# A change to a kernel

A Trainium2 kernel in Tile. Each change is traced through the code before it is run; then its result is given, and at the end why.

## The inputs

From the reference program:

~~~python
kernel_name = 'mk_conv_seq_d4_conv_nhwc256_015a15'
~~~

The reference program's inputs, by name, type and shape:

~~~text
x: float32 [4, 64, 256, 256]
L0_conv_z: float32 [1, 256, 33]
L0_conv_Xw1: float32 [33, 64]
L0_conv_Xb1: float32 [64]
L0_conv_Xw2: float32 [64, 64]
L0_conv_Xb2: float32 [64]
L0_conv_Xw3: float32 [64, 64]
L0_conv_Xb3: float32 [64]
L0_conv_Xwo: float32 [64, 64]
L0_conv_Xfreq: float32 [1, 64]
L0_conv_Yw1: float32 [33, 64]
L0_conv_Yb1: float32 [64]
L0_conv_Yw2: float32 [64, 64]
L0_conv_Yb2: float32 [64]
L0_conv_Yw3: float32 [64, 64]
L0_conv_Yb3: float32 [64]
L0_conv_Ywo: float32 [64, 64]
L0_conv_Yfreq: float32 [1, 64]
L0_conv_bias: float32 [64]
L1_conv_z: float32 [1, 256, 33]
L1_conv_Xw1: float32 [33, 64]
L1_conv_Xb1: float32 [64]
L1_conv_Xw2: float32 [64, 64]
L1_conv_Xb2: float32 [64]
L1_conv_Xw3: float32 [64, 64]
L1_conv_Xb3: float32 [64]
L1_conv_Xwo: float32 [64, 64]
L1_conv_Xfreq: float32 [1, 64]
L1_conv_Yw1: float32 [33, 64]
L1_conv_Yb1: float32 [64]
L1_conv_Yw2: float32 [64, 64]
L1_conv_Yb2: float32 [64]
L1_conv_Yw3: float32 [64, 64]
L1_conv_Yb3: float32 [64]
L1_conv_Ywo: float32 [64, 64]
L1_conv_Yfreq: float32 [1, 64]
L1_conv_bias: float32 [64]
L2_conv_v: float32 [2, 1, 1, 256, 256]
L2_conv_conv_w: float32 [2, 64, 64]
L2_conv_tau: float32 [2, 1, 1, 256, 256]
L3_conv_z: float32 [1, 256, 33]
L3_conv_Xw1: float32 [33, 64]
L3_conv_Xb1: float32 [64]
L3_conv_Xw2: float32 [64, 64]
L3_conv_Xb2: float32 [64]
L3_conv_Xw3: float32 [64, 64]
L3_conv_Xb3: float32 [64]
L3_conv_Xwo: float32 [64, 64]
L3_conv_Xfreq: float32 [1, 64]
L3_conv_Yw1: float32 [33, 64]
L3_conv_Yb1: float32 [64]
L3_conv_Yw2: float32 [64, 64]
L3_conv_Yb2: float32 [64]
L3_conv_Yw3: float32 [64, 64]
L3_conv_Yb3: float32 [64]
L3_conv_Ywo: float32 [64, 64]
L3_conv_Yfreq: float32 [1, 64]
L3_conv_bias: float32 [64]
~~~

## The kernel

This version passes the check below.

~~~python
import math
import numpy as np
import concourse.bass as bass
import concourse.tile as tile
from concourse import mybir
from concourse._compat import with_exitstack
F32 = mybir.dt.float32
F32R = mybir.dt.float32r
AF = mybir.ActivationFunctionType
ALU = mybir.AluOpType
PSUM = bass.MemoryType.PSUM
DRAM = bass.MemoryType.DRAM
B, C, S, EMB, ORD = 4, 64, 256, 33, 64
P = 128
ROW = S + P
GT = 4
BUFS = {"res": 1, "y": 3, "co": 2}
INV_2PI = float(np.float32(1.0 / (2.0 * math.pi)))
MAGIC = float(1.5 * 2.0**23)
C1 = 6.28125
C2 = 2028.0 / 2.0**20
C3 = float(np.float32(2.0 * math.pi - C1 - C2))
PI_IN = float(np.nextafter(np.float32(math.pi), np.float32(0)))
def ap(t, offset, dims):
    return bass.AP(tensor=t.tensor, offset=t.offset + offset, ap=dims)
@with_exitstack
def conv_seq_kernel(ctx, tc, x, fz, fw, bias, decay, haar, haar_row, factors, vt, taut, wmix, out):
    nc = tc.nc
    const = ctx.enter_context(tc.tile_pool(name="const", bufs=1))
    dram = ctx.enter_context(tc.tile_pool(name="dram", bufs=1, space=DRAM))
    zpool = ctx.enter_context(tc.tile_pool(name="zpool", bufs=1))
    tp = ctx.enter_context(tc.tile_pool(name="toep", bufs=5))
    io = ctx.enter_context(tc.tile_pool(name="io", bufs=2))
    mx = ctx.enter_context(tc.tile_pool(name="mx", bufs=2))
    psm = ctx.enter_context(tc.tile_pool(name="psm", bufs=4, space=PSUM))
    psx = ctx.enter_context(tc.tile_pool(name="psx", bufs=2, space=PSUM))
    hbt = const.tile([P, P], F32, name="hbt")
    hb = const.tile([P, P], F32R, name="hb")
    hbr = const.tile([P, P], F32R, name="hbr")
    hrow = const.tile([P, 2, P], F32, name="hrow")
    hsinv, ident = hrow[:, 0, :], hrow[:, 1, :]
    wb = const.tile([P, 2, P], F32, name="wb")
    bsb = const.tile([P, 3, C], F32, name="bsb")
    z = zpool.tile([P, 2, S, C], F32, name="z")
    sd = zpool.tile([P, 8, 2, 2, P], F32, name="sd")
    keep = [dram.tile([C, P, 2, 2, P], F32, name=f"keep{b}") for b in range(B)]
    coef = [dram.tile([2, C, P, S], F32, name=f"coef{b}") for b in range(B)]
    scales = dram.tile([S // 4 // GT, P, 2, GT, 16], F32, name="scales")
    pads = [dram.tile([C, 2, ROW], F32, name=f"pad{layer}") for layer in range(3)]
    late = dram.tile([B, C, P, 2, S], F32, name="late")
    room = z.rearrange("p h r c -> p (h r c)")
    free = [0]
    def part(n, parts=P):
        free[0] += n
        return room[:parts, free[0] - n : free[0]]
    dsb = part(S + 1)
    def filters(layer, queue):
        fz_sb, fw_sb = part(S + P, EMB), part(3 * P + 4)
        par = 3 * P
        st = {}
        def load():
            nc.sync.dma_start(fz_sb, fz[layer])
            queue.dma_start(fw_sb, fw[layer])
        def begin(n):
            ps = bank(f"fp{layer}_{n}").rearrange("p m s -> p (m s)")[:, :S]
            if n == 0:
                nc.tensor.matmul(ps, fz_sb[:, S:], fz_sb[:, :S], start=True, stop=True)
            else:
                nc.tensor.matmul(ps, fw_sb[:, (n - 1) * P : n * P], st["h"], start=True, stop=True)
            u, k = st["u"], st["k"] = part(S), part(S)
            nc.vector.tensor_scalar(
                u, ps, fw_sb[:, par + n : par + n + 1], fw_sb[:, par + 3 : par + 4], ALU.add, ALU.mult
            )
            nc.vector.tensor_scalar(k, u, INV_2PI, MAGIC, ALU.mult, ALU.add)
            nc.vector.tensor_scalar(k, k, -MAGIC, None, ALU.add)
        def finish(n):
            u, k, h = st["u"], st["k"], part(S)
            for c in (C1, C2, C3):
                nc.vector.scalar_tensor_tensor(u, k, -c, u, ALU.mult, ALU.add)
            nc.vector.tensor_scalar(u, u, PI_IN, -PI_IN, ALU.min, ALU.max)
            nc.scalar.activation(h, u, AF.Sin)
            st["h"] = h
        def end():
            ps = bank(f"fo{layer}").rearrange("p m s -> p (m s)")[:, :S]
            nc.tensor.matmul(ps, fw_sb[:, 2 * P : 3 * P], st["h"], start=True, stop=True)
            f = part(ROW)
            nc.vector.memset(f[:, S:], 0.0)
            nc.vector.scalar_tensor_tensor(f[:, :S], ps, dsb[:, S:], dsb[:, :S], ALU.mult, ALU.mult)
            for axis, queue in enumerate((nc.scalar, nc.sync)):
                queue.dma_start(pads[layer][:, axis, :], f[axis * C : (axis + 1) * C])
            st["f"] = f
        def warm(n):
            ps = psx.tile([P, 2, S], F32, name=f"warm{layer}", tag="mix")
            for i in range(n):
                nc.tensor.matmul(ps[:, i % 2, :], st["f"][:, :P], st["f"][:, :S], start=True, stop=True)
        steps = [(lambda n=n, do=do: do(n)) for n in range(3) for do in (begin, finish)]
        return [load, *steps, end, warm]
    def constants():
        signs = part(P)
        nc.sync.dma_start(hbt, haar[0])
        nc.sync.dma_start(signs, haar[1])
        nc.sync.dma_start(hrow, haar_row)
        nc.vector.memset(wb, 0.0)
        for r in range(2):
            nc.sync.dma_start(wb[r * C : (r + 1) * C, r, :], wmix)
        nc.scalar.copy(hb, signs)
        nc.scalar.copy(hbr, hbt)
    def tables():
        free[0] = S + 1
        vts, fac = (part(2 * 16 * S // 4).rearrange("p (i g k) -> p i g k", i=2, k=16) for _ in range(2))
        def load():
            nc.sync.dma_start(vts[:, 0], vt)
            nc.sync.dma_start(vts[:, 1], taut)
            nc.sync.dma_start(fac, factors)
        def scale(i):
            nc.vector.tensor_mul(vts[:, i], vts[:, i], fac[:, i])
            nc.sync.dma_start(
                scales[:, :, i].rearrange("n p g j -> p n (g j)"), vts[:, i].rearrange("p (n g) j -> p n (g j)", g=GT)
            )
        return [load, lambda: scale(0), lambda: scale(1)]
    def toeplitz(layer, c, name):
        t = tp.tile([P, 2, S], F32, name=name, tag="toep")
        nc.sync.dma_start(t, ap(pads[layer], c * 2 * ROW, [[1, P], [ROW, 2], [1, S]]))
        return t
    def bank(name):
        return psm.tile([P, 2, S], F32, name=name, tag="mm")
    def contract(ps, src, t):
        for m in range(2):
            nc.tensor.matmul(ps[:, m, :], src[:, 0, m * P : (m + 1) * P], t[:, ::-1], start=True, stop=False)
            nc.tensor.matmul(ps[:, m, P:], src[:, 1, m * P : (m + 1) * P], t[:, : P - 1 : -1], start=False, stop=True)
    def first(b, st, key, layer, new):
        def run(c):
            s = st[c]
            ps = bank(f"p{new}_{b}_{c}")
            contract(ps, s[key], s[layer][:, 0, :])
            a = io.tile([P, 2, S], F32, name=f"{new}_{b}_{c}", tag="mid")
            nc.scalar.copy(a, ps)
            s[new] = a
        return run
    def second(b, st, key, layer, res, new, tag, ahead=None):
        def run(c):
            s = st[c]
            if ahead is not None:
                s[ahead] = toeplitz(ahead, c, f"t{ahead}_{b}_{c}")
            ps = bank(f"p{new}_{b}_{c}")
            contract(ps, s[key], s[layer][:, 1, :])
            y = io.tile([P, 2, S], F32, name=f"{new}_{b}_{c}", tag=tag, bufs=BUFS[tag])
            nc.vector.scalar_tensor_tensor(y, s[res], bsb[:, layer, c : c + 1], ps, ALU.mult, ALU.add)
            s[new] = y
        return run
    def butterfly(b):
        d = mx.tile([P, 2, C], F32, name=f"bfly_{b}", tag="mag")
        nc.vector.tensor_sub(d, z[:, :, 0, :], z[:, :, 1, :])
        nc.vector.tensor_add(z[:, :, 0, :], z[:, :, 0, :], z[:, :, 1, :])
        nc.vector.tensor_copy(z[:, :, 1, :], d)
    events = []
    def at(tick, place, run, unit):
        events.append((tick, place, len(events), run, unit))
    def stream(stages, ticks):
        for unit, tick in enumerate(ticks):
            for s, stage in enumerate(stages):
                if stage is not None:
                    at(tick + s, -s, stage, unit)
    def convolutions(b, ticks, in_parts=(), border=None):
        st = {}
        def after(tick, n):
            return tick if border is None or tick < border or n < C // 4 - 2 else border + 3 * (tick - border)
        def load(c):
            xt = io.tile([P, 2, S], F32, name=f"x_{b}_{c}", tag="in", bufs=3)
            nc.sync.dma_start(xt, x[b, c].rearrange("(k p) w -> p k w", p=P))
            st[c] = {"x": xt, 0: toeplitz(0, c, f"t0_{b}_{c}")}
        last_second = second(b, st, "a1", 1, "y0", "y1", "res")
        def pairs(c):
            last_second(c)
            v = st.pop(c)["y1"].rearrange("p k (w e) -> p k w e", e=2)
            t = sd[:, c % 8]
            nc.vector.tensor_add(t[:, :, 0, :], v[:, :, :, 0], v[:, :, :, 1])
            nc.vector.tensor_sub(t[:, :, 1, :], v[:, :, :, 0], v[:, :, :, 1])
            nc.scalar.dma_start(keep[b][c], t)
        def levels(steps):
            def run(n):
                t = sd[:, n % 2 * 4 : n % 2 * 4 + 4]
                for step in steps:
                    v = t[:, :, :, 0, :].rearrange("p c k (w e) -> p (c k) w e", e=2 * step)
                    even, odd = v[:, :, :, 0], v[:, :, :, step]
                    nc.vector.tensor_sub(odd, even, odd)
                    nc.vector.scalar_tensor_tensor(even, even, 2.0, odd, ALU.mult, ALU.subtract)
            return run
        parts = {}
        def split(c):
            w = parts[c] = mx.tile([P, 2, 2, S], F32R, name=f"sp_{b}_{c}", tag="sp", bufs=1)
            t = sd[:, c % 8].rearrange("p k e w -> p k (e w)")
            nc.scalar.copy(w[:, 0], t)
            nc.vector.tensor_tensor(w[:, 1], t, w[:, 0].bitcast(F32), ALU.subtract)
        def down(c):
            ps = bank(f"pz_{b}_{c}")
            flat = "p k w -> p (k w)"
            if c in in_parts:
                for i in range(2):
                    nc.tensor.matmul(
                        ps.rearrange(flat), hbr, parts[c][:, i].rearrange(flat), start=(i == 0), stop=(i == 1)
                    )
            else:
                nc.tensor.matmul(
                    ps.rearrange(flat), hbt, sd[:, c % 8].rearrange("p k e w -> p (k e w)"), start=True, stop=True
                )
            t = io.tile([P, 2, S], F32, name=f"co_{b}_{c}", tag="co", bufs=BUFS["co"])
            nc.scalar.copy(t, ps)
            nc.sync.dma_start(coef[b][:, c].rearrange("k p w -> p k w"), t)
        stream(
            [load, first(b, st, "x", 0, "a0"), second(b, st, "a0", 0, "x", "y0", "y", ahead=1), first(b, st, "y0", 1, "a1"), pairs],
            ticks,
        )
        for n in range(C // 4):
            end = ticks[4 * n + 3] + 4
            for s, steps in enumerate([(1,), (2, 4), (8, 16, 32, 64)]):
                at(after(end + 1 + s, n), 1, levels(steps), n)
            for j in range(4):
                if 4 * n + j in in_parts:
                    at(after(end + 3 + j, n), 2, split, 4 * n + j)
                at(after(end + 4 + j, n), 2, down, 4 * n + j)
        return after(ticks[-1] + 11, C // 4 - 1)
    def mixing(b, start, n_act):
        st = {}
        def load(g):
            f = mx.tile([P, 2, S], F32, name=f"f_{b}_{g}", tag="f", bufs=3)
            nc.sync.dma_start(f, coef[b].rearrange("k c p w -> (k c) p w")[:, 2 * g : 2 * g + 2])
            st[g] = {"f": f}
            if g % GT == 0:
                t = mx.tile([P, 2, GT, 16], F32, name=f"vt_{b}_{g}", tag="vt")
                nc.sync.dma_start(t, scales[g // GT])
                st["vt", g // GT] = t
        def scale(g, i):
            return st["vt", g // GT][:, i, g % GT, :]
        def over(g, i, n):
            return scale(g, i)[:, :n].unsqueeze(2).to_broadcast([P, n, C])
        def mix(g):
            f = st[g]["f"]
            ps = psx.tile([P, 2, 2, S], F32, name=f"px_{b}_{g}", tag="mix")
            for q in range(2):
                for h in range(2):
                    nc.tensor.matmul(
                        ps[:, h, q, :],
                        f[:, q, h * P : (h + 1) * P],
                        wb.rearrange("p r n -> p (r n)"),
                        start=True,
                        stop=True,
                    )
            if g == 0:
                one, two = ps[:, :, 0, :P], ps[:, :, 0, P:]
                d = mx.tile([P, 2, P], F32, name=f"d_{b}", tag="mag")
                nc.vector.tensor_copy(d, two)
                nc.vector.tensor_sub(two, one, d)
                nc.vector.tensor_add(one, one, d)
            f4 = mx.tile([P, 16, C], F32, name=f"f4_{b}_{g}", tag="f4")
            px = ps.rearrange("p h q (r i o) -> p (h q r i) o", r=2, i=2)
            n = 16 - n_act
            nc.vector.tensor_tensor(f4[:, :n], px[:, :n], over(g, 0, n), ALU.mult)
            for j in range(n, 16):
                nc.scalar.mul(f4[:, j], px[:, j], scale(g, 0)[:, j : j + 1])
            st[g]["f4"] = f4
        def shrink(g):
            f4 = st[g]["f4"]
            mag = mx.tile([P, 16, C], F32, name=f"mag_{b}_{g}", tag="mag")
            nc.scalar.activation(mag, f4, AF.Abs)
            nc.scalar.activation(f4, f4, AF.Sign)
            nc.vector.tensor_sub(mag, mag, over(g, 1, 16))
            st[g]["mag"] = mag
        def signed(g):
            mag = st[g]["mag"]
            nc.vector.scalar_tensor_tensor(mag, mag, 0.0, st[g]["f4"], ALU.max, ALU.mult)
        def add(g):
            parts = st.pop(g)["mag"].rearrange("p (h r i) o -> p h r i o", h=2, i=2)
            nc.vector.tensor_add(z[:, :, 4 * g : 4 * g + 4, :], parts[:, :, :, 0, :], parts[:, :, :, 1, :])
        for g in range(S // 4):
            at(start + g - 2, 0, load, g)
            for s, stage in enumerate([mix, shrink, signed, add]):
                at(start + g + s, -1 - s, stage, g)
    def inverse(b, start, put_off):
        st = {}
        def fetch(c):
            if c == 0:
                butterfly(b)
            r = mx.tile([P, 2, 2, P], F32, name=f"r_{b}_{c}", tag="f", bufs=3)
            nc.sync.dma_start(r, keep[b][c])
            a = mx.tile([P, 2, 2, P], F32, name=f"zc_{b}_{c}", tag="mag")
            nc.scalar.copy(a, z[:, :, :, c].rearrange("p h (i k) -> p h k i", k=2))
            st[c] = {"r": r, "z": a}
        def rows(c):
            a = st[c]["z"]
            ps = psm.tile([P, 2, 2, P], F32, name=f"pw_{b}_{c}", tag="mm")
            for m in range(2):
                nc.tensor.matmul(ps[:, m, 0, :], a[:, 0, m, :], hsinv, start=True, stop=True)
                nc.tensor.transpose(ps[:, m, 1, :], a[:, 1, m, :], ident)
            w = mx.tile([P, 2, 2, 2, P], F32R, name=f"w_{b}_{c}", tag="f4")
            nc.scalar.copy(w[:, 0], ps)
            nc.vector.tensor_tensor(w[:, 1], ps, w[:, 0].bitcast(F32), ALU.subtract)
            st[c]["w"] = w
            if c not in put_off:
                st[c][2] = toeplitz(2, c, f"t2_{b}_{c}")
        def cols(c):
            ps = psm.tile([P, 2, 2, P], F32, name=f"pu_{b}_{c}", tag="mm")
            flat = "p m e w -> p (m e w)"
            for i in range(2):
                nc.tensor.matmul(
                    ps.rearrange(flat), hb, st[c]["w"][:, i].rearrange(flat), start=(i == 0), stop=(i == 1)
                )
            t = io.tile([P, 2, 2, P], F32, name=f"t_{b}_{c}", tag="res", bufs=BUFS["res"])
            nc.vector.scalar_tensor_tensor(t, st[c]["r"], 0.5, ps, ALU.mult, ALU.add)
            u = io.tile([P, 2, S], F32, name=f"u_{b}_{c}", tag="y", bufs=BUFS["y"])
            v = u.rearrange("p m (w e) -> p m w e", e=2)
            nc.vector.tensor_add(v[:, :, :, 0], t[:, :, 0, :], t[:, :, 1, :])
            nc.vector.tensor_sub(v[:, :, :, 1], t[:, :, 0, :], t[:, :, 1, :])
            st[c]["u"] = u
        ends = last(b, st, nc.scalar)
        for c in range(C):
            at(start + c, -1, fetch, c)
            at(start + c + 1, -9, rows, c)
            at(start + c + 2, -8, cols, c)
            if c in put_off:
                at(start + c + 3, -5, lambda c: nc.scalar.dma_start(late[b, c], st.pop(c)["u"]), c)
            else:
                for s, stage in enumerate(ends):
                    at(start + c + 3 + s, s - 7, stage, c)
    def last(b, st, queue):
        return [
            first(b, st, "u", 2, "a3"),
            second(b, st, "a3", 2, "u", "y3", "co"),
            lambda c: queue.dma_start(out[b, c].rearrange("(k p) w -> p k w", p=P), st.pop(c)["y3"]),
        ]
    def convolution(which, ticks):
        for (b, c), tick in zip(which, ticks):
            st = {}
            def load(c, b=b, st=st):
                u = io.tile([P, 2, S], F32, name=f"v_{b}_{c}", tag="in", bufs=3)
                nc.sync.dma_start(u, late[b, c])
                st[c] = {"u": u, 2: toeplitz(2, c, f"t2_{b}_{c}")}
            for s, stage in enumerate([load, *last(b, st, nc.sync)]):
                at(tick + s, -s, stage, c)
    def spread(begin, end, n=C):
        return [begin + i * (end - begin - 1) // (n - 1) for i in range(n)]
    put_off = [c for c in range(C) if c % 5 in (2, 4)]
    one, two, three = filters(0, nc.scalar), filters(1, nc.scalar), filters(2, nc.sync)
    one[0]()
    nc.sync.dma_start(dsb, decay)
    two[0]()
    nc.sync.dma_start(bsb, ap(bias, 0, [[0, P], [C, 3], [1, C]]))
    for do in (one[1], one[2], two[1], one[3], one[4], two[2], one[5], one[6], two[3], one[7], *two[4:7]):
        do()
    one[8](6)
    two[7]()
    two[8](9)
    for tick, do in enumerate([constants, None, None, *three[:-1], *tables()], 4):
        if do is not None:
            at(tick, 3, lambda unit, do=do: do(), 0)
    groups = S // 4
    ready = convolutions(0, range(C), in_parts=range(C))
    ahead = C
    start = ready + 3
    for b in range(B):
        mixing(b, start, 12 if b + 1 < B else 8)
        end = start + groups + 3
        if b + 1 < B:
            ready = convolutions(b + 1, spread(ahead, end + 2), in_parts=range(0, C, 2 if b == 0 else 1), border=end)
        else:
            convolution(
                [(i, c) for i in range(B - 1) for c in sorted(put_off)], spread(start - 2, end + 2, (B - 1) * len(put_off))
            )
        inverse(b, end, put_off if b + 1 < B else ())
        start = max(end + C, ready + 3)
        ahead = start - 3
    for _, _, _, stage, unit in sorted(events, key=lambda e: e[:3]):
        stage(unit)
def _haar_order():
    down = np.zeros((P, 2), np.int64)
    for q in range(2):
        down[0, q] = q
        n = 1
        while n < P:
            down[n : 2 * n, q] = 2 * n + q * n + np.arange(n)
            n *= 2
    local = np.zeros(P, np.int64)
    n = 1
    while n < P:
        length = P // n
        local[length // 2 :: length] = n + np.arange(n)
        n *= 2
    along = np.concatenate([local, P + np.arange(P)])
    return down.reshape(-1), along, local
def _haar_local():
    h = np.zeros((P, P))
    h[0] = 1.0 / 16.0
    n = 1
    while n < P:
        length = P // n
        for i in range(n):
            h[n + i, i * length : i * length + length // 2] = length**-0.5
            h[n + i, i * length + length // 2 : (i + 1) * length] = -(length**-0.5)
        n *= 2
    return h.astype(np.float32)
def _decay():
    t = np.linspace(0.0, 1.0, S)
    deltas = np.linspace(math.log(0.01) / 1.5, math.log(0.01) / 0.3, C)
    d = np.exp(-t[None, :] * np.abs(deltas)[:, None]).astype(np.float32)[:, ::-1]
    scale = np.repeat(np.array([1.0 / (2 * S), 1.0], np.float32), C)
    return np.concatenate([np.tile(d, (2, 1)), scale[:, None]], axis=1)
def kernel(**inputs):
    import concourse.bacc as _bacc
    from concourse.bass_utils import run_bass_kernel_spmd as _run
    g = {k: np.asarray(v) for k, v in inputs.items()}
    def lay(a):
        return np.ascontiguousarray(a)
    layers = ("L0", "L1", "L3")
    fz, fw = [], []
    for n in layers:
        fz.append(np.concatenate([g[f"{n}_conv_z"][0, ::-1].T, g[f"{n}_conv_Xw1"], g[f"{n}_conv_Yw1"]], axis=1))
        w = np.zeros((2, ORD, 3 * P + 4), np.float32)
        for i, a in enumerate("XY"):
            for k, name in enumerate(("w2", "w3", "wo")):
                w[i, :, k * P + i * ORD : k * P + (i + 1) * ORD] = g[f"{n}_conv_{a}{name}"]
            for k, name in enumerate(("b1", "b2", "b3", "freq")):
                w[i, :, 3 * P + k] = g[f"{n}_conv_{a}{name}"].reshape(ORD)
        fw.append(w.reshape(P, 3 * P + 4))
    down, along, level = _haar_order()
    def coefficients(a):
        a = a.reshape(2, S, S)[:, down][:, :, along]
        return lay(a.reshape(2, S // 4, 4, 2, P).transpose(4, 1, 3, 2, 0).reshape(P, S // 4, 16))
    local = _haar_local()
    half = (local * np.where(np.arange(P) == 0, math.sqrt(2.0), 1.0)[:, None]).astype(np.float32)
    scaled = (half * np.float32(math.sqrt(0.5)))[level]
    rows = np.repeat(np.abs(local).max(axis=1), 2).reshape(1, S // 4, 1, 4, 1)
    signs = np.sign(local)
    factors = np.stack(
        [
            (rows**power * np.stack([first, np.full(P, second)], axis=1).reshape(P, 1, 2, 1, 1) * np.ones((1, 2))).reshape(
                P, S // 4, 16
            )
            for power, first, second in ((2, np.abs(scaled).max(axis=1), 0.5), (1, np.ones(P), math.sqrt(0.5)))
        ],
        axis=1,
    ).astype(np.float32)
    arrays = {
        "x": lay(g["x"]),
        "fz": lay(np.stack(fz)),
        "fw": lay(np.stack(fw)),
        "bias": lay(np.stack([g[f"{n}_conv_bias"] for n in layers])),
        "decay": _decay(),
        "haar": lay(np.stack([signs.T, signs])),
        "haar_row": lay(np.stack([scaled, np.eye(P, dtype=np.float32)], axis=1)),
        "factors": lay(factors),
        "vt": coefficients(g["L2_conv_v"]),
        "taut": coefficients(g["L2_conv_tau"]),
        "wmix": lay(g["L2_conv_conv_w"].transpose(2, 0, 1).reshape(C, 2 * C)),
    }
    nc = _bacc.Bacc("TRN2", target_bir_lowering=False, num_devices=1)
    args = [
        nc.dram_tensor(f"in_{n}", a.shape, mybir.dt.from_np(a.dtype), kind="ExternalInput").ap()
        for n, a in arrays.items()
    ]
    args.append(nc.dram_tensor("out_y", (B, C, S, S), F32, kind="ExternalOutput").ap())
    with tile.TileContext(nc) as tc:
        conv_seq_kernel(tc, *args)
    r = _run(nc, [{f"in_{n}": a for n, a in arrays.items()}], core_ids=[0])
    return r.results[0]["out_y"]
~~~

## The check

Each version is built for the chip and then run in the instruction-level simulator with its race detector on. The run must end, and the outputs must be finite and agree with the reference within bounds. A version can fail by a data race, a semaphore race, a deadlock, NaN or inf, wrong values, a read of memory that it has not written, or a refusal by the build. The simulator fills memory that was never written with NaN and refuses most reads of bytes that still belong to an earlier tile. Tile gives a tile its slot at its first write; tiles of one tag take their slots in the order in which the code first writes them, while other ready work may be reordered; a deadlock over slots is found when the kernel is built.

## Change 1, to the kernel above

~~~diff
--- before.py
+++ after.py
@@ -14,6 +14,7 @@
 P = 128
 ROW = S + P
 GT = 4
+EARLY = 8
 BUFS = {"res": 1, "y": 3, "co": 2}
 INV_2PI = float(np.float32(1.0 / (2.0 * math.pi)))
 MAGIC = float(1.5 * 2.0**23)
@@ -34,7 +35,6 @@
     mx = ctx.enter_context(tc.tile_pool(name="mx", bufs=2))
     psm = ctx.enter_context(tc.tile_pool(name="psm", bufs=4, space=PSUM))
     psx = ctx.enter_context(tc.tile_pool(name="psx", bufs=2, space=PSUM))
-    hbt = const.tile([P, P], F32, name="hbt")
     hb = const.tile([P, P], F32R, name="hb")
     hbr = const.tile([P, P], F32R, name="hbr")
     hrow = const.tile([P, 2, P], F32, name="hrow")
@@ -96,7 +96,7 @@
         steps = [(lambda n=n, do=do: do(n)) for n in range(3) for do in (begin, finish)]
         return [load, *steps, end, warm]
     def constants():
-        signs = part(P)
+        signs, hbt = part(P), part(P)
         nc.sync.dma_start(hbt, haar[0])
         nc.sync.dma_start(signs, haar[1])
         nc.sync.dma_start(hrow, haar_row)
@@ -161,10 +161,14 @@
             for s, stage in enumerate(stages):
                 if stage is not None:
                     at(tick + s, -s, stage, unit)
-    def convolutions(b, ticks, in_parts=(), border=None):
+    def convolutions(b, ticks, borders=()):
         st = {}
         def after(tick, n):
-            return tick if border is None or tick < border or n < C // 4 - 2 else border + 3 * (tick - border)
+            for border in borders:
+                left = sum(t < border + 2 for t in ticks) // 4
+                if left - 2 <= n < left and tick >= border:
+                    return border + 3 * (tick - border)
+            return tick
         def load(c):
             xt = io.tile([P, 2, S], F32, name=f"x_{b}_{c}", tag="in", bufs=3)
             nc.sync.dma_start(xt, x[b, c].rearrange("(k p) w -> p k w", p=P))
@@ -195,15 +199,8 @@
         def down(c):
             ps = bank(f"pz_{b}_{c}")
             flat = "p k w -> p (k w)"
-            if c in in_parts:
-                for i in range(2):
-                    nc.tensor.matmul(
-                        ps.rearrange(flat), hbr, parts[c][:, i].rearrange(flat), start=(i == 0), stop=(i == 1)
-                    )
-            else:
-                nc.tensor.matmul(
-                    ps.rearrange(flat), hbt, sd[:, c % 8].rearrange("p k e w -> p (k e w)"), start=True, stop=True
-                )
+            for i in range(2):
+                nc.tensor.matmul(ps.rearrange(flat), hbr, parts[c][:, i].rearrange(flat), start=(i == 0), stop=(i == 1))
             t = io.tile([P, 2, S], F32, name=f"co_{b}_{c}", tag="co", bufs=BUFS["co"])
             nc.scalar.copy(t, ps)
             nc.sync.dma_start(coef[b][:, c].rearrange("k p w -> p k w"), t)
@@ -216,8 +213,7 @@
             for s, steps in enumerate([(1,), (2, 4), (8, 16, 32, 64)]):
                 at(after(end + 1 + s, n), 1, levels(steps), n)
             for j in range(4):
-                if 4 * n + j in in_parts:
-                    at(after(end + 3 + j, n), 2, split, 4 * n + j)
+                at(after(end + 3 + j, n), 2, split, 4 * n + j)
                 at(after(end + 4 + j, n), 2, down, 4 * n + j)
         return after(ticks[-1] + 11, C // 4 - 1)
     def mixing(b, start, n_act):
@@ -339,7 +335,8 @@
                 at(tick + s, -s, stage, c)
     def spread(begin, end, n=C):
         return [begin + i * (end - begin - 1) // (n - 1) for i in range(n)]
-    put_off = [c for c in range(C) if c % 5 in (2, 4)]
+    put_off = [[c for c in range(C) if c % 5 in (2, 4)]] * 2 + [range(2, C, 3), ()]
+    deferred = [(b, c) for b in range(B) for c in put_off[b]]
     one, two, three = filters(0, nc.scalar), filters(1, nc.scalar), filters(2, nc.sync)
     one[0]()
     nc.sync.dma_start(dsb, decay)
@@ -354,21 +351,32 @@
         if do is not None:
             at(tick, 3, lambda unit, do=do: do(), 0)
     groups = S // 4
-    ready = convolutions(0, range(C), in_parts=range(C))
-    ahead = C
-    start = ready + 3
+    ready = [convolutions(0, range(C))]
+    begin = C
+    start = ready[0] + 3
+    ends, ahead = [], []
     for b in range(B):
-        mixing(b, start, 12 if b + 1 < B else 8)
-        end = start + groups + 3
+        ends.append(start + groups + 3)
+        mixing(b, start, 12 if b + 1 < B else 7)
+        if b == 0:
+            ahead = spread(begin, ends[0] + 2)
+            ready.append(convolutions(1, ahead, borders=ends))
+        elif b == 1:
+            ahead = spread(begin, ends[1] + 2, C + EARLY)
+            ready.append(convolutions(2, ahead[:C]))
+            ahead = ahead[C:]
+        elif b == 2:
+            more = spread(begin, ends[2] + 2, C - EARLY)
+            ready.append(convolutions(3, ahead + more, borders=ends[1:]))
+            gaps = sorted(set(range(begin, ends[2] + 2)) - set(more))
+            convolution(deferred[: len(gaps)], gaps)
+            deferred = deferred[len(gaps) :]
+        else:
+            convolution(deferred, spread(start - 2, ends[3] + 2, len(deferred)))
+        inverse(b, ends[b], put_off[b])
         if b + 1 < B:
-            ready = convolutions(b + 1, spread(ahead, end + 2), in_parts=range(0, C, 2 if b == 0 else 1), border=end)
-        else:
-            convolution(
-                [(i, c) for i in range(B - 1) for c in sorted(put_off)], spread(start - 2, end + 2, (B - 1) * len(put_off))
-            )
-        inverse(b, end, put_off if b + 1 < B else ())
-        start = max(end + C, ready + 3)
-        ahead = start - 3
+            start = max(ends[b] + C, ready[b + 1] + 3)
+            begin = start - 3
     for _, _, _, stage, unit in sorted(events, key=lambda e: e[:3]):
         stage(unit)
 def _haar_order():
~~~

### Trace

1. The diff, in order.
 - `EARLY = 8` is new.
 - `hbt` leaves `const` and becomes a `part(P)` view of `z`.
 - `convolutions` takes `borders`; `after` stretches the ticks of up to two groups per border.
 - `down` always does two F32R matmuls with `hbr`. `split` (tag `sp`, bufs 1) runs for every c.
 - `put_off` is now one list per batch, and `deferred` lists the (b, c) pairs.
 - The main loop gets new ticks for batches 2 and 3 and places deferred convolutions in gaps. Order changes on the tags `toep`, `in`, `mid`, `y`, `res`, `co`, `mm`, and on the eight `sd` slots.

2. `hbt`. Is it written before its read? `nc.sync.dma_start(hbt, haar[0])` precedes `nc.scalar.copy(hbr, hbt)` in `constants`, at tick 4. The first `down` is at tick 3+4+4 = 11. Parts use 257 + 3·3460 + 256 = 10893 of the 32768 floats of `z`. Mixing writes `z` much later. No other line reads `hbt` now.

3. Operands of `down`. `hbr` is F32R and `parts[c]` is F32R, 512 columns, one 2 KiB bank, start then stop. This is the form batch 0 already used, and its operands stay in SBUF with the output in PSUM. Legal.

4. Ticks. Batch 0: 0..63, ready 74, start 77, `ends[0]` = 77+64+3 = 144. Batch 1: `spread(64, 146)` gives 64 + i·81//63, ending 139 (c=59), 141, 142, 143, 145. Its ready is 144+3·12 = 180. Next start = max(208, 183) = 208, begin 205, `ends[1]` = 275.
 Batch 2 and the early part of batch 3: `spread(205, 277, 72)` = 205 + i·71//71 = 205+i. Batch 2 loads at 205..268 and batch 3's c=0..7 at 269..276, with no hole.
 Then start = 339, begin 336, `ends[2]` = 406; `more` = 336 + i·71//55, up to 407.

5. `sd` slots. Does `pairs` overwrite a slot that `split`, which runs before `down`, still has to read? Within unit ticks, `down(c)` is at ticks[4n+3]+8+j and `pairs(c+8)` at one tick later. At the batch 2/3 seam: `down(56)` at 272, batch 3 `pairs(0)` at 273; `down(60)` at 276, `pairs(4)` at 277. Batch 3 groups 0 and 1 are stretched: downs at 290..299 and 302..311, while `pairs(8)` comes at 340. Last groups: `down(52)` at 404, `pairs(60)` at 407. Data order holds.

6. `sp` with one slot. Batch 2 splits end at 278, batch 3's begin at 287; group 13's end at 406, group 14's begin at 412. Within a tick `down(j)` was appended before `split(j+1)`. No overlap.

7. `late`. The 16 gap convolutions take batch 0 entries at ticks from 336, written by 210. Batch 2 entries are written by 471 and read from about tick 468+34·70//54 = 512. Each read follows its write in code order.

8. `toep` at the new seam. At tick 277 `rows(1)` wants a sixth tile: T2(0), T0(6), T0(7), T1(4), T1(5) are live. Is that a deadlock? T1(4) is freed by the matmuls of `pairs(4)`, which do not need T2(1), so the DMA only waits for them. This tag alone makes no cycle.

9. `y` (3 slots) and `res` (1 slot) at the same seam, with `inverse(1, 275)`. A load at tick t writes `y0` at t+2 (place -2); its last reader is the `scalar_tensor_tensor` of `pairs` at t+4 (place -4). `cols(c)` runs at 277+c, place -8, writing `t` in `res`, then `u` in `y`.
 - Tick 276: `y0(5)` is written (load 274).
 - Tick 277: `cols(0)` writes `u(0)`; `pairs(4)` frees `y0(4)`; `y0(6)` is written (load 275).
 - Tick 278, place -8: `cols(1)` writes `t(1)` into `res`, then needs a `y` slot for `u(1)`. The three holders are `u(0)`, `y0(5)`, `y0(6)`.

10. Can any holder be released without `u(1)`?
 - `y0(5)`: its last reader writes `y1(5)`, tag `res`, at 278 place -4. The order on `res` is `t(1)`, then `y1(5)`, with one slot. `t(1)` is freed only after the `tensor_add` and `tensor_sub` that write `u(1)`. Blocked.
 - `y0(6)`: its last reader writes `y1(6)`, later still on `res`. Blocked.
 - `u(0)`: its last reader is `second` of the layer-2 pair at 279, place -6, which needs an `mm` bank. At 279, place -7, `first` for c=1 comes earlier on `mm`, and its matmuls read `u(1)`. c=1 is not put off (1%5 = 1), so this stage exists. Tiles of a tag are first written in code order, so the bank of `second` comes after a bank that needs `u(1)`. Blocked.
 All three close a cycle. Reordering other ready work cannot open it, as each link is a data dependence or a tag order.

11. Does this count fit the version that passes? There batch 2 had `spread(205, 277)` over 64: loads 272, 273, 274, 276. At `u(1)` only loads 274 and 275 could hold a `y0`, and 275 was a hole: `u(0)`, one `y0`, `u(1)` make three. At border 144 the pair is 143 and 144, and 144 is a hole too, unchanged now. The full unit spacing of `C + EARLY` in 72 ticks removes the hole.

12. Border 406: the pair is 405 and 406. 405 is batch 3's load; 406 is a gap filled by `convolution`, whose tiles use `in`, `mid` and `co`, not `y`. That seam holds three on this tag. The last phase has 55 deferred units instead of 75, so it is lighter.

13. Weighing. Data order, space and operands hold. The `y`/`res`/`mm` cycle at ticks 277 to 279 follows from fixed tag order and does not depend on timing, so the forecast is that scheduling finds no slot for `u_1_1` and the build reports a deadlock before any value is computed.

Verdict before the run: it deadlocks (chance of passing: 5 in 100).

### Result

The version deadlocked.

~~~text
DeadlockException: Deadlock detected!
Tile vt_2_8_18074 (needed by I-18075, InstDMACopy from kernel.py::227) is waiting for a slot of tag 'vt' of pool 'mx' (bufs=2); all of that tag's slots are held by vt_2_0_17538, vt_2_4_17824.
Tile x_3_10_17590 (needed by I-17591, InstDMACopy from kernel.py::174) is waiting for a slot of tag 'in' of pool 'io' (bufs=3); all of that tag's slots are held by x_3_7_15445, x_3_8_17495, x_3_9_17540.
Tile r_1_5_15678 (needed by I-15679, InstDMACopy from kernel.py::281) is waiting for a slot of tag 'f' of pool 'mx' (bufs=3); all of that tag's slots are held by r_1_2_15502, r_1_3_15571, r_1_4_15633.
Tile u_1_1_15535 (needed by I-15536, InstTensorTensor from kernel.py::308) is waiting for a slot of tag 'y' of pool 'io' (bufs=3); all of that tag's slots are held by u_1_0_15473, y0_3_5_15432, y0_3_6_15500.
Tile y1_3_5_15550 (needed by I-15551, InstTensorScalarPtr from kernel.py::148) is waiting for a slot of tag 'res' of pool 'io' (bufs=1); all of that tag's slots are held by t_1_1_15533.
Tile t2_1_5_15690 (needed by I-15691, InstDMACopy from kernel.py::123) is waiting for a slot of tag 'toep' of pool 'toep' (bufs=5); all of that tag's slots are held by t1_3_6_15493, t1_3_7_15562, t2_1_0_15406, t2_1_1_15466, t2_1_3_15592.
Tile zc_1_6_15710 (needed by I-15711, InstTensorCopy from kernel.py::283) is waiting for a slot of tag 'mag' of pool 'mx' (bufs=2); all of that tag's slots are held by zc_1_4_15635, zc_1_5_15680.
Tile sp_3_0_15909 (needed by I-15910, InstTensorCopy from kernel.py::197) is waiting for a slot of tag 'sp' of pool 'mx' (bufs=1); all of that tag's slots are held by sp_2_63_15581.
If the tiles on a line above must be live at the same time, raise bufs= for their tag or give some of them another tag.
  line 469, in kernel: with tile.TileContext(nc) as tc:
~~~

## Trying a fix

Steps 9 and 10 found it: `u_1_1` waits on `u_1_0`, `y0_3_5` and `y0_3_6`, while `y1_3_5` waits for `t_1_1`. Step 11 names the trigger: 72 loads in 72 ticks. A repair must restore the empty load tick 275; 71 loads do.

~~~diff
--- before.py
+++ after.py
@@ -15,5 +15,5 @@
 ROW = S + P
 GT = 4
-EARLY = 8
+EARLY = 7
 BUFS = {"res": 1, "y": 3, "co": 2}
 INV_2PI = float(np.float32(1.0 / (2.0 * math.pi)))
~~~

The spread becomes 205 + i·71//70: loads through 274, then 276. At tick 278 `u_1_1` finds only `u_1_0` and `y0_3_5` held. Batch 3 group 1 now completes with load 336, its first `down` at 344 before `pairs(12)` at 346. Gaps fall to 15 and 56 units remain. The main risk is the unstretched downs of batch 2 at 276 to 279 beside the inverse; their bank and `co` tiles are brief, so passing is likely. Chance of passing: 77 in 100.

The patched version passed the check.

The run confirms the patched version for the check; it was not run on a chip. `EARLY = 7` cures the fault there with slot counts unchanged. It gives up one of eight early loads, moves the load of c=7 and the levels, splits and downs of group 1 of batch 3 into the next phase, and moves one deferred unit into the last. The cause's "must restore the empty load tick" is too strong: another order of stages could also break the cycle. No hunk was tested alone.

## Why change 1 failed

The rule is slot order. The setup gives it: tiles of one tag are first written in code order, and a tag's slots are limited. What protected these lines before the change was an empty load tick: spread(205, 277) over 64 units left no load at 275, so a `y` slot was free beside the single `res` slot. In the patched version 71 loads leave the same tick empty, with `BUFS` unchanged.

On a chip. The build stops while the instructions are being ordered, so no program exists and nothing reaches a chip.

The trace in hindsight. The forecast was right, by the cause reported, and steps 9 and 10 decided it. Step 2 is false in "Parts use 257 + 3·3460 + 256 = 10893": `tables()` sets `free[0] = S + 1` before `constants` runs. The mark peaks at 257 + 3·772 + 2·2688 = 7949, and afterwards reaches 4353 + 256 + 2688 = 7297. The space still fits. Step 7 is loose in "at ticks from 336": the loads of `more` begin 336, 337, 338, 339, 341, so the first gap is 340; its conclusion stands, since the batch 0 entries are written by 209. The `mm` link of `u_1_0` in step 10 is derived from the code and is not named by the message. Step 8's claim that `toep` alone makes no cycle is not contradicted: the list shows a `toep` wait at `t2_1_5`, likely as a consequence, and the patched version passes with the five slots of that tag. The failing build did not settle steps 5 to 7 and 12. The patched version passes with slightly different ticks for batch 3, which supports their conclusions without testing those exact numbers.

To carry over. When a change packs loads closer before a phase seam, list the holders of each small tag at the first ticks of the new phase, and check whether at least one of them can be freed without the tile that waits. A release can depend on that tile through data, through any full tag, or through the order of first writes on a tag, as `u_1_0` does on `mm`. A rounding hole in the old tick sequence may have been the free slot.
